# A change to a kernel

A Trainium2 kernel in raw Bass. Each change is traced through the code before it is run; then its result is given, and at the end why.

## The inputs

From the reference program:

~~~python
kernel_name = 'mk_xattn_seq_d2_seqx_r8_a694d0'
~~~

The reference program's inputs, by name, type and shape:

~~~text
x: float32 [16, 256, 128]
ctx_1024: float32 [16, 1601, 128]
mask_BxSxS_ik0: int32 [16, 256, 256]
mask_BxSxS2_if1: int32 [16, 256, 1601]
L0_xattn_sa_wq: float32 [128, 128]
L0_xattn_sa_bq: float32 [128]
L0_xattn_sa_wk: float32 [128, 128]
L0_xattn_sa_bk: float32 [128]
L0_xattn_sa_wv: float32 [128, 128]
L0_xattn_sa_bv: float32 [128]
L0_xattn_sa_wo: float32 [128, 128]
L0_xattn_sa_bo: float32 [128]
L0_xattn_ca_wq: float32 [128, 128]
L0_xattn_ca_bq: float32 [128]
L0_xattn_ca_wk: float32 [128, 128]
L0_xattn_ca_bk: float32 [128]
L0_xattn_ca_wv: float32 [128, 128]
L0_xattn_ca_bv: float32 [128]
L0_xattn_ca_wo: float32 [128, 128]
L0_xattn_ca_bo: float32 [128]
L0_xattn_ln1_g: float32 [128]
L0_xattn_ln1_b: float32 [128]
L0_xattn_ln2_g: float32 [128]
L0_xattn_ln2_b: float32 [128]
L0_xattn_ln3_g: float32 [128]
L0_xattn_ln3_b: float32 [128]
L0_xattn_router_w: float32 [128, 8]
L0_xattn_router_b: float32 [8]
L0_xattn_e_w1: float32 [8, 128, 512]
L0_xattn_e_b1: float32 [8, 512]
L0_xattn_e_w2: float32 [8, 512, 128]
L0_xattn_e_b2: float32 [8, 128]
L1_xattn_norm1_w: float32 [128]
L1_xattn_norm2_w: float32 [128]
L1_xattn_norm3_w: float32 [128]
L1_xattn_sa_wq: float32 [128, 128]
L1_xattn_sa_wk: float32 [128, 128]
L1_xattn_sa_wv: float32 [128, 128]
L1_xattn_sa_wo: float32 [128, 128]
L1_xattn_ca_wq: float32 [128, 128]
L1_xattn_ca_wk: float32 [128, 128]
L1_xattn_ca_wv: float32 [128, 128]
L1_xattn_ca_wo: float32 [128, 128]
L1_xattn_gate_w: float32 [8, 128]
L1_xattn_exp_w1: float32 [8, 512, 128]
L1_xattn_exp_w2: float32 [8, 128, 512]
L1_xattn_sh_w1: float32 [512, 128]
L1_xattn_sh_w2: float32 [128, 512]
~~~

## The kernel

This version passes the check below. Parts that the changes do not touch are left out, as marked.

~~~python
from contextlib import ExitStack
from dataclasses import dataclass, field
import numpy as np
import concourse.bass as bass
from concourse import mybir
F32 = mybir.dt.float32
F32R = mybir.dt.float32r
BF16 = mybir.dt.bfloat16
I32 = mybir.dt.int32
U32 = mybir.dt.uint32
ALU = mybir.AluOpType
ACT = mybir.ActivationFunctionType
AX = mybir.AxisListType.X
B, S, D, SK = 16, 256, 128, 1601
H, HD = 16, 8
P = 128
QT = S // P
HG = 4
NG = H // HG
GR = HG * HD
QROWS = 3 * GR
HP = 32
ROWS = 3 * HD
MROW = ROWS
VW = HD + 1
VCOLS = H * VW
VPAD = HP - VW
E0, E1, FF, TOPK = 8, 8, 512, 2
NF = FF // P
EPS = 1e-5
BIG = 2.0 ** 100
SCALE = float(1.0 / np.sqrt(np.float32(HD)))
# ... lines 33 to 38 stand in the diff
EXPERT_SLOTS = 2
LAST = 2 * B
def spans(n, step):
    return [(a, min(step, n - a)) for a in range(0, n, step)]
def wide(ap, n):
    return ap.unsqueeze(1).to_broadcast([ap.shape[0], n, ap.shape[1]])
@dataclass(eq=False)
class Step:
# ... lines 47 to 56 left out
    batch: object = None
    last: bool = False
    of: dict = field(default_factory=dict)
# ... lines 60 to 71 stand in the diff
A_RING = ("XT", "SS", "WS", "SC", "OPT", "EBT", "EF")
def cost_of(item):
    if isinstance(item, list):
        return sum(cost_of(x) for x in item)
# ... lines 76 to 97 stand in the diff
        while model:
            if id(step) in model.ready:
                return model.ready[id(step)]
            model = model.older
        return 0
# ... lines 103 to 149 stand in the diff
NEAR, AHEAD = 0.05, 30.0
def weave(model, length, *lists):
    queues = []
    for begin, end, steps in lists:
        timed = spaced(steps)
        total, done, queue = sum(cost for _, cost in timed), 0.0, []
        for x, cost in timed:
            place = length * (begin + (end - begin) * (done + cost_of(x) / 2) / total)
# ... lines 158 to 163 left out
    while any(queues):
        soonest = min(queue[-1][0] for queue in queues if queue)
        best = None
        for which, queue in enumerate(queues):
            if not queue or queue[-1][0] > soonest + AHEAD:
                continue
            place, piece = queue[-1]
# ... lines 171 to 174 left out
            idle = sum(trial.add(x) for x in piece)
            if best is None or idle + NEAR * place < best[0]:
                best = idle + NEAR * place, which
        if best is None:
            raise ValueError("steps wait for each other")
        _, piece = queues[best[1]].pop()
        for x in piece:
            model.add(x)
            pending.discard(id(x))
# ... lines 184 to 192 stand in the diff
class Plan:
    def __init__(self):
        self.at = {}
        self.waiting, self.ahead = [], []
        self.model = Model()
    def make(self, kind, needs="", **more):
        step = Step(kind, **more)
        step.of = {name: self.at[name] for name in needs.split() if name in self.at}
        return step
    def put(self, name, *args, **more):
        step = self.make(*args, **more)
        self.at[name] = step
        return step
# ... lines 206 to 223 left out
    def mask(self, p, i, batch):
        load = self.put("words", "ML", p=p, i=i, batch=batch)
# ... lines 226 to 228 left out
    def self_attention(self, l, p):
        out = []
        if l:
            out += [self.put("rms", "RM1", "x_in", l=l, role="s", i=8, p=p),
                    self.put("normed", "RM2", "rms", l=l, role="s", i=8, p=p)]
        xt = self.put("xs", "XT", "normed" if l else "x_in", l=l, role="s", p=p)
# ... lines 235 to 259 stand in the diff
        out.append(self.put("ots", "OT", "ws", l=l, role="s", p=p))
        out.append(self.put("opts", "OPT", "ots", l=l, role="s", p=p))
        out.append(self.put(("mid", p), "OPM", "opts x_in", l=l, role="s", p=p))
        self.at["x_in_read"] = self.at["mid", p]
        mid = self.at["mid", p]
        if l:
            first = self.put("rms", "RM1", l=l, role="s", i=9, p=p)
            first.of["x"] = mid
            out += [first, self.put("normed", "RM2", "rms", l=l, role="s", i=9, p=p)]
        else:
            first = self.put("lns", "LN1", l=l, role="s", i=2, p=p)
            first.of["x"] = mid
            out += [first, self.put("normed", "LN2", "lns", l=l, role="s", i=2, p=p)]
# ... lines 273 to 283 stand in the diff
            out.append(step)
# ... lines 285 to 291 stand in the diff
    def move_keys(self, g):
        return [self.put(("moved", g), "KD", "kl sc", g=g)]
    def maxima(self, l, p, g):
        out = []
        for qt, c, j in ((qt, c, j) for qt in range(QT) for c in range(4) for j in (2, 0)):
# ... lines 297 to 303 stand in the diff
        return out
    def maximum_rows(self, l, p, g):
        return [self.put("nr", "NR", "mc", l=l, p=p, g=g),
                self.put(("nc", g), "NC", "nr", l=l, p=p, g=g)]
    def scores(self, l, p, g, kp, pair):
        kn = P if kp < KP - 1 else SK - 12 * P
        out = self.waiting.pop(0) if self.waiting and (pair or kp != 1) else []
        steps = []
# ... lines 312 to 317 left out
        if pair:
            for kt in key_tiles(sc):
                step = self.make("WV", l=l, p=p, g=g, i=kp, j=kt, kn=kn, last=kt == KT - 1)
# ... lines 321 to 327 left out
    def attention(self, t):
        out = []
        for g in range(NG):
            for kp in range(KP):
# ... lines 332 to 334 left out
                for pair in (0, 2):
                    sums, steps = self.scores(t // B, t % 2, g, kp, pair)
# ... lines 337 to 366 left out
        count = E0 if l == 0 else E1 + 1
# ... lines 368 to 409 left out
    def hidden(self, l, p, e):
        out = []
        for half in range(2):
            step = self.put(("hidden", e), "EF", "xeT", l=l, p=p, i=e, c=half)
            step.of["load"] = self.at["load", 0, e]
            out.append(step)
# ... lines 416 to 426 stand in the diff
        return [step]
# ... lines 428 to 446 stand in the diff
            x.slot = x.i % EXPERT_SLOTS
            x.c = loaded.get((x.j, x.slot), 0)
            loaded[x.j, x.slot] = x.c + 1
# ... lines 450 to 454 left out
        x.of = {k: v for k, v in x.of.items() if v is not None and id(v) in place}
# ... lines 456 to 496 left out
def nth(x):
    return x.n + 1
def in_ring(x):
    return x.ring + 1
# ... lines 501 to 504 left out
def wait_made(engine, M, x):
    if x.kind in D_RING:
        engine.wait_ge(M["d_read"], in_ring(x))
    elif x.kind in A_RING:
        engine.wait_ge(M["a_read"], in_ring(x))
    elif x.kind == "LX":
        engine.wait_ge(M["x_loaded"], 16 * nth(x))
    elif x.kind == "LN2":
        engine.wait_ge(M["ln_scaled"], nth(x))
    elif x.kind == "RM2":
        engine.wait_ge(M["rm_done"], nth(x))
# ... lines 516 to 534 stand in the diff
            for made in x.of.values():
                wait_made(pe, M, made)
            for qt in range(QT):
                last = pe.transpose(tile[:, qt * P:(qt + 1) * P], source[:, qt, :], T["ident"][:])
            last.then_inc(M["a_made"], 1)
# ... lines 540 to 548 stand in the diff
            for kt in range(QT):
                last = pe.matmul(tile[:, kt * VCOLS:(kt + 1) * VCOLS], T["xT_s"][:, kt * P:(kt + 1) * P],
                                 T["w_val"][:, x.l, 0, :], start=True, stop=True)
            last.then_inc(M["d_made"], 1)
        elif x.kind in ("MS", "SS"):
# ... lines 554 to 564 stand in the diff
            for y in scores:
                if y is not x:
                    wait_empty(pe, M, y)
# ... lines 568 to 574 stand in the diff
                    for h in range(2):
                        rows = head_rows(y.j + h, HP)
                        last = pe.matmul(tile[:, h * BANK + half * S:h * BANK + (half + 1) * S],
                                         T["qs"][rows, y.g, some], T["ks"][rows, y.g, :], start=False, stop=half == 1)
                    if half == 1:
# ... lines 580 to 586 stand in the diff
        elif x.kind in ("NS", "NC"):
            if x.kind == "NS":
                maxima = T["nm_s"]
                pe.wait_ge(M["d_read"], in_ring(x.of["ms"]))
            else:
                maxima = T["nm_c"]
                pe.wait_ge(M["maxima_made"], nth(x.of["nr"]))
# ... lines 594 to 606 left out
        elif x.kind in ("MC", "SC"):
            steps = x.beat or [x]
            maxima = [y for y in steps if y.kind == "MC"]
            scores = [y for y in steps if y.kind == "SC"]
            for y in scores:
                if y is not x:
                    wait_empty(pe, M, y)
                if "nc" in y.of:
                    pe.wait_ge(M["d_read"], in_ring(y.of["nc"]))
                if "mask" in y.of:
                    pe.wait_ge(M["masks_made"], nth(y.of["mask"]))
# ... lines 618 to 624 stand in the diff
                    kt = 2 * y.i + half
# ... lines 626 to 638 stand in the diff
                        pe.wait_ge(M["kc_moved", y.g], 16 * MOVES * y.of["moved"].c)
                    for h in range(2):
                        rows = head_rows(y.j + h, HP)
# ... lines 642 to 644 left out
                    last.then_inc(M["d_made"], 1)
        elif x.kind == "WV":
# ... lines 647 to 654 left out
            half = x.j % 2 * S
# ... lines 656 to 679 left out
        elif x.kind == "OPM":
            pe.wait_ge(M["a_read"], in_ring(x.of["opts" if x.role == "s" else "optc"]))
            for qt in range(QT):
                last = pe.matmul(tile[:, qt * D:(qt + 1) * D], T["oT_" + x.role][:, qt * P:(qt + 1) * P],
                                 T["w_out"][:, x.l, int(x.role == "e"), :], start=True, stop=True)
            last.then_inc(M["d_made"], 1)
# ... lines 686 to 699 stand in the diff
            pe.wait_ge(M["a_read"], in_ring(x.of["xeT"]))
            for qt in range(QT):
                last = pe.matmul(tile[:, qt * E0:(qt + 1) * E0], T["xT_e"][:, qt * P:(qt + 1) * P],
                                 T["router"][:, x.l, :], start=True, stop=True)
            last.then_inc(M["d_made"], 1)
        elif x.kind == "EBT":
            pe.wait_ge(M["rt_done"], nth(x.of["comb"]))
            for qt in range(QT):
                last = pe.transpose(tile[0:E0, qt * P:(qt + 1) * P], T["comb"][:, qt, 0:E0], T["ident"][:])
# ... lines 709 to 715 left out
        elif x.kind == "EF":
            load = x.of["load"]
            if x.c == 0:
                pe.wait_ge(M["expert_loaded", 0, load.slot], 16 * (load.c + 1))
            for half in range(2):
                f = 2 * x.c + half
                last = pe.matmul(tile[:, half * S:(half + 1) * S], T["w_in"][load.slot][:, f * P:(f + 1) * P],
                                 T["xT_e"][:], start=True, stop=True)
# ... lines 724 to 751 stand in the diff
            dve.tensor_tensor(T["vs"][:, 0:n].rearrange("p (k v) -> p k v", k=QT),
                              tile[:, 0:n].rearrange("p (k v) -> p k v", k=QT), wide(T["b_val"][:, x.l, 0, :], QT),
# ... lines 754 to 760 stand in the diff
            dve.tensor_tensor(q[:, x.g, :], tile[:, 0:S], q[:, x.g, :].bitcast(F32), ALU.add).then_inc(M["d_read"], 1)
# ... lines 762 to 768 stand in the diff
                mask = T["mcross_q"][x.p][:, x.i, x.k0:x.k0 + CHUNK]
                for h in range(2):
                    some = tile[:, h * BANK:h * BANK + CHUNK]
                    done = dve.tensor_tensor_reduce(some, some, mask, 1.0, -3e38, ALU.add, ALU.max,
                                                    T["chunk_max"][:, x.g % 2, x.i, x.j + h, x.c:x.c + 1])
            done.then_inc(M["d_read"], 1)
        elif x.kind == "NR":
            dve.wait_ge(M["d_read"], in_ring(x.of["mc"]))
            dve.tensor_reduce(T["nm_c"][:].rearrange("p q (j r) -> p q j r", j=HG)[:, :, :, MROW],
                              T["chunk_max"][:, x.g % 2], AX, ALU.max, negate=True).then_inc(M["maxima_made"], 1)
# ... lines 779 to 785 stand in the diff
                              rden[:].unsqueeze(3).to_broadcast([P, QT, H, HD]), ALU.mult).then_inc(M["d_read"], 1)
        elif x.kind == "OPM":
            old, new = (T["x_in"], T["mid"][x.p]) if x.role == "s" else (T["mid"][x.p], T["xe"][x.p])
            for made in ("x_in", "mid"):
                if made in x.of:
                    wait_made(dve, M, x.of[made])
            if "stored" in x.of:
                dve.wait_ge(M["stored"], 16 * nth(x.of["stored"]))
            dve.tensor_tensor(new[:].rearrange("p a d -> p (a d)"), tile[:, 0:QT * D],
                              old[:].rearrange("p a d -> p (a d)"), ALU.add).then_inc(M["d_read"], 1)
        elif x.kind == "LN1":
            value = T["mid"][x.p] if x.role == "s" else T["xe"][x.p]
# ... lines 798 to 807 left out
        elif x.kind == "RM1":
            value = normalized(T, x)
# ... lines 810 to 815 left out
        elif x.kind == "KC":
            high, low = T["k_hi"][:, x.k0:x.k0 + x.kn], T["k_lo"][:, x.k0:x.k0 + x.kn]
            bias = T["b_k"][:, x.l:x.l + 1]
            for made in x.of.values():
                if made.kind == "KD":
                    dve.wait_ge(M["kc_moved", made.g], 16 * MOVES * made.c)
            dve.tensor_scalar(high, tile[:, 0:x.kn], bias, None, ALU.add).then_inc(M["key_high"], 1)
            dve.wait_ge(M["key_high"], nth(x))
# ... lines 824 to 837 stand in the diff
                "p (a b) -> p a b", a=dest.shape[1])
            if "ss" in x.of:
                dve.wait_ge(M["a_made"], in_ring(x.of["ss"]))
            dve.wait_ge(M["words_loaded"], 16 * nth(x.of["words"]))
            dve.tensor_scalar(dest, view, 0, -BIG, ALU.is_equal, ALU.mult).then_inc(M["masks_made"], 1)
        elif x.kind in ("RT", "R2", "R3"):
# ... lines 844 to 854 left out
                    dve.tensor_copy(lg[:], logits).then_inc(M["d_read"], 1)
# ... lines 856 to 873 left out
            if x.kind == "R3":
# ... lines 875 to 888 left out
                    rt.mark(dve.tensor_scalar(T["comb"][:, qt, 0:E0], T["iota"][:], idxf[:, qt, 1:2],
                                              gate[:, qt, 1:2], ALU.is_equal, ALU.mult))
                dve.wait_ge(rt.sem, rt.n)
                dve.tensor_tensor(T["comb"][:, :, 0:E0], T["comb"][:, :, 0:E0], T["pick"][:],
                                  ALU.add).then_inc(M["rt_done"], 1)
        elif x.kind == "EBM":
            flat = T["xe"][x.p][:].rearrange("p a d -> p (a d)")
            wait_made(dve, M, x.of["xe"])
            dve.tensor_tensor(flat, tile[:, 0:QT * D], flat, ALU.add).then_inc(M["d_read"], 1)
# ... lines 898 to 924 stand in the diff
            n = S * len(key_tiles(x))
            act.activation(probs_of(T, x)[0:x.kn, x.j, 0:n], tile[0:x.kn, 0:n], ACT.Exp,
                           scale=SCALE).then_inc(M["a_read"], 1)
# ... lines 928 to 941 left out
        elif x.kind == "EF" and x.l == 0:
            for half in range(2):
                f = 2 * x.c + half
                done = act.activation(T["hidden"][x.i % 2][:, f, :], tile[:, half * S:(half + 1) * S], ACT.Gelu,
                                      bias=T["b_hid"][:, x.i, f:f + 1])
            done.then_inc(M["a_read"], 1)
        elif x.kind == "EF":
            act.activation(T["hidden"][x.i % 2][:, 2 * x.c:2 * x.c + 2, :].rearrange("p a b -> p (a b)"), tile[:],
                           ACT.Tanh, scale=0.5).then_inc(M["a_read"], 1)
def normalized(T, x):
    if x.l == 0:
        return T["mid"][x.p] if x.role == "s" else T["xe"][x.p]
    return T["x_in"] if x.i == 8 else T["mid"][x.p] if x.i == 9 else T["xe"][x.p]
def pool_program(pool, T, M, order):
# ... lines 956 to 971 stand in the diff
            for made in x.of.values():
                if made is not turned:
                    wait_made(pool, M, made)
            pool.wait_ge(M["a_made"], in_ring(turned))
            pool.tensor_tensor(value[:], value[:], wide(T["rows"][:, row, :], QT),
                               ALU.add).then_inc(M["bias_added"], 1)
        elif x.kind == "LN1":
            pool.wait_ge(M["ln_var"], nth(x))
            pool.tensor_tensor(T["rstd_" + x.role][:], T["mean_var_" + x.role][:, :, 1], T["halves"][:],
                               ALU.pow).then_inc(M["ln_root"], 1)
        elif x.kind == "LN2":
            value = normalized(T, x)
# ... lines 984 to 989 left out
            scaled.mark(pool.tensor_tensor(value[:], value[:], wide(T["rows"][:, x.i, :], QT), ALU.mult))
            pool.wait_ge(scaled.sem, scaled.n)
            pool.tensor_tensor(value[:], value[:], wide(T["rows"][:, x.i + 1, :], QT),
                               ALU.add).then_inc(M["ln_scaled"], 1)
# ... lines 994 to 997 left out
        elif x.kind == "RM2":
            value, tmp, rstd = normalized(T, x), T["tmp_" + x.role], T["rstd_" + x.role]
# ... lines 1000 to 1004 left out
            pool.tensor_tensor(tmp[:], tmp[:], wide(T["rows"][:, x.i, :], QT), ALU.mult).then_inc(M["rm_done"], 1)
# ... lines 1006 to 1049 left out
    for kind, name in (("LX", "x_loaded"), ("CL", "ctx_loaded"), ("ML", "words_loaded"), ("ST", "stored")):
        count = sum(x.kind == kind for x in order)
# ... lines 1052 to 1073 left out
def program(ctx, nc, t, out):
    pe, dve, act, pool, sp = nc.tensor, nc.vector, nc.scalar, nc.gpsimd, nc.sync
    def sb(name, shape, dtype=F32):
        return ctx.enter_context(nc.sbuf_tensor(name, shape, dtype))
    def psum(name, shape):
        return ctx.enter_context(nc.psum_tensor(name, shape, F32))
    def pair(name, shape, dtype=F32):
        return [sb(f"{name}{n}", shape, dtype) for n in range(2)]
    T = {
        "ident": sb("ident", [P, P]), "ident_b": sb("ident_b", [P, P], BF16), "iota": sb("iota", [P, E0]),
        "causal_q": sb("causal_q", [P, QT, S], BF16), "causal_k": sb("causal_k", [P, QT, S], BF16),
        "w_pad": sb("w_pad", [P, 2, 3, NG, P]), "b_pad": sb("b_pad", [P, 2, 3, NG]),
        "low_rows": sb("low_rows", [P, 2]), "w_key": sb("w_key", [P, 2, D]), "w_val": sb("w_val", [P, 2, 2, VCOLS]),
        "w_out": sb("w_out", [P, 2, 2, D]), "b_k": sb("b_k", [P, 2]), "b_val": sb("b_val", [P, 2, 2, VCOLS]),
        "rows": sb("rows", [P, 11, D]), "router": sb("router", [P, 2, E0]), "router_b": sb("router_b", [P, E0]),
        "b_hid": sb("b_hid", [P, E0, NF]), "b_eo": sb("b_eo", [E0, D]), "halves": sb("halves", [P, 2]),
        "ctxT": sb("ctxT", [P, SK]), "k_hi": sb("k_hi", [P, SK], F32R), "k_lo": sb("k_lo", [P, SK], F32R),
        "mask_words": sb("mask_words", [P, SK], I32), "kc": sb("kc", [P, NG, SK], F32R),
        "vc": pair("vc", [P, KT * VCOLS + VPAD]), "vs": sb("vs", [P, QT * VCOLS + VPAD]),
        "qs": sb("qs", [P, NG, S], F32R), "ks": sb("ks", [P, NG, S], F32R), "qc": pair("qc", [P, NG, S], F32R),
        "q_sum": pair("q_sum", [P, NG, S]), "q_high": sb("q_high", [P, NG, S], F32R),
# ... lines 1095 to 1101 left out
        "x_in": sb("x_in", [P, QT, D]), "mid": pair("mid", [P, QT, D]), "xe": pair("xe", [P, QT, D]),
        "xT_s": sb("xT_s", [P, S]), "xT_c": sb("xT_c", [P, S]), "xT_e": sb("xT_e", [P, S]),
        "tmp_s": sb("tmp_s", [P, QT, D]), "tmp_e": sb("tmp_e", [P, QT, D]), "oT_s": sb("oT_s", [P, S]),
# ... lines 1105 to 1111 stand in the diff
        T["stats_" + role] = sb("stats_" + role, [P, QT, 6])
        T["mean_var_" + role] = sb("mean_var_" + role, [P, QT, 2])
        T["rstd_" + role] = sb("rstd_" + role, [P, QT])
        T["rden_" + role] = sb("rden_" + role, [P, QT, H])
    M = {name: ctx.enter_context(nc.semaphore(name)) for name in NAMES + ("stored",)}
    for g in range(NG):
        M["kc_moved", g] = ctx.enter_context(nc.semaphore(f"kc_moved{g}"))
    for n in range(EXPERT_SLOTS):
        for part in range(2):
            M["expert_loaded", part, n] = ctx.enter_context(nc.semaphore(f"expert_loaded{part}{n}"))
# ... lines 1122 to 1131 left out
    for tile in (T["b_pad"], T["low_rows"], T["w_pad"], T["nm_s"], T["nm_c"]):
        dve.memset(tile[:], 0.0)
    dve.memset(T["vs"][:], 0.0)
    for values in T["vc"]:
# ... lines 1136 to 1142 left out
    dve.tensor_copy(T["ident_b"][:], T["ident"][:])
# ... lines 1144 to 1206 left out
        return np.repeat(w.reshape(D, NG, 1, GR), 3, axis=2).reshape(D, NG, QROWS)
# ... lines 1208 to 1261 left out
~~~

## The check

Each version is built for the chip and then run in the instruction-level simulator with its race detector on. The run must end, and the outputs must be finite and agree with the reference within bounds. A version can fail by a data race, a semaphore race, a deadlock, NaN or inf, wrong values, a read of memory that it has not written, or a refusal by the build. The simulator fills memory that was never written with NaN and refuses most reads of bytes that still belong to an earlier tile.

## Change 1, to the kernel above

~~~diff
--- before.py
+++ after.py
@@ -33,6 +33,7 @@
 KT = 13
 KP = 7
 BANK = 512
+KEYS = 401
 CHUNK = 404
 LEAD = 2
 CHUNKS = (0, 399, 798, 1197)
@@ -60,12 +61,13 @@
     n: int = 0
     ring: int = 0
     slot: int = 0
-    prior: object = None
+    banks: list = field(default_factory=list)
+    priors: list = field(default_factory=list)
     beat: list = field(default_factory=list)
     led: bool = False
-COST = {"SC": 0.2, "WV": 0.42, "MC": 0.1, "MS": 0.8, "SS": 0.35, "WS": 0.85, "QP": 1.75, "KC": 1.6, "VC": 1.4,
-        "EF": 0.87, "ES": 1.8, "OT": 0.9, "OPT": 0.45, "OPM": 0.3, "XT": 0.45, "EBT": 0.3, "EBM": 0.3, "RT": 0.2,
-        "NC": 0.45, "NS": 0.45, "SV": 0.5}
+COST = {"SC": 0.16, "WV": 0.47, "MC": 0.06, "MS": 0.8, "SS": 0.35, "WS": 0.9, "QP": 0.9, "KC": 0.7, "VC": 0.75,
+        "EF": 0.87, "ES": 0.9, "OT": 0.9, "OPT": 0.3, "OPM": 0.45, "XT": 0.3, "EBT": 0.3, "EBM": 0.45, "RT": 0.2,
+        "NC": 0.3, "NS": 0.3, "SV": 0.55}
 LATER = {"XT": 1.5, "RM1": 1.5, "LN1": 1.5, "RM2": 3.5, "LN2": 4.0, "OT": 2.0, "OPT": 1.5, "OPM": 1.0, "RT": 3.0,
          "R2": 3.0, "R3": 3.0, "EBT": 1.5, "EBM": 1.0, "NS": 1.5, "ML": 8.0}
 D_RING = ("QP", "SV", "MS", "NS", "MC", "NC", "OT", "OPM", "KC", "VC", "RT", "EBM", "ES")
@@ -76,22 +78,26 @@
     return item.k0 if item.kind == "PAUSE" else COST.get(item.kind, 0.05)
 def spaced(steps):
     return [(x, cost_of(x) + (0 if isinstance(x, list) else LATER.get(x.kind, 0))) for x in steps]
-DRAIN = {"QP": 1.3, "KC": 2.65, "VC": 1.0, "SV": 0.5, "MS": 1.2, "NS": 0.45, "NC": 0.45, "MC": (1.0, 1.4), "OT": 0.9,
-         "OPM": 0.45, "RT": (1.2, 1.6), "EBM": 0.45, "ES": 0.6, "SC": 0.6, "SS": 0.6, "WS": 0.4, "XT": 0.4, "OPT": 0.4,
-         "EF": (0.9, 0.6), "EBT": 0.3, "NR": 0.3, "LN1": 1.0, "RM1": 0.7, "MK": 1.2, "R2": 1.8, "R3": 1.5, "LN2": 2.7,
-         "RM2": 1.6, "RS": 0.8}
-FILL = {"QP": 1.9, "KC": 1.65, "VC": 1.6, "SV": 0.6, "MS": 0.75, "NS": 0.45, "NC": 0.45, "MC": 0.33, "OT": 1.0, "OPM": 0.5,
-        "RT": 0.5, "EBM": 0.6, "ES": 1.95, "SC": (0.25, 0.53), "SS": 0.45, "WS": 1.1, "XT": 0.45, "OPT": 0.45, "EF": 1.0,
-        "EBT": 0.3, "WV": 0.33, "LX": 3.0, "CL": 8.0, "KD": 10.0, "ML": 8.0, "EL": 4.0, "ST": 3.0}
-HOP, TABLE, SPLIT = 0.12, 1.3, 3.6
+DVE_US = {"QP": 0.62, "KC": 0.98, "VC": 0.52, "SV": 0.37, "MS": 1.14, "NS": 0.33, "NC": 0.33, "MC": (0.92, 1.07), "OT": 0.9,
+          "OPM": 0.34, "RT": (0.6, 1.4), "EBM": 0.34, "ES": 0.31, "NR": 0.2, "LN1": 1.0, "RM1": 0.7, "MK": 0.8, "R2": 1.8,
+          "R3": 1.6}
+ACT_US = {"SC": 0.495, "SS": 0.495, "WS": 0.29, "XT": 0.29, "OPT": 0.29, "EF": (0.72, 0.5), "EBT": 0.27, "WV": 0.29}
+POOL_US = {"LN2": 3.1, "RM2": 1.5, "RS": 0.75}
+FILL = {"QP": 0.87, "KC": 0.68, "VC": 0.74, "SV": 0.5, "MS": 0.8, "NS": 0.22, "NC": 0.22, "MC": 0.06, "OT": 0.9,
+        "OPM": 0.43, "RT": 0.1, "EBM": 0.43, "ES": 0.9, "SC": (0.16, 0.43), "SS": 0.35, "WS": 0.87, "XT": 0.22, "OPT": 0.22,
+        "EF": 0.87, "EBT": 0.2, "WV": 0.43, "LX": 3.0, "CL": 8.0, "KD": 10.0, "ML": 8.0, "EL": 4.0, "ST": 3.0}
+SHAPES = {"SC": ("FR", "R"), "MC": "RR", "MS": "FR", "SS": "FR", "WV": "CC", "WS": "CC"}
+PE_OUT, IN_PE, PASS, TURN, TABLE, SPLIT = 0.2, 0.13, 0.1, 0.1, 1.3, 2.1
+PAIRS = ("MS", "MC", "OT")
+BANKS = 7
 BY_READER = {"OPM": ("x_in", "mid", "stored"), "EBM": ("xe",), "ES": ("xe", "comb"), "MC": ("mask",)}
-LENGTH = (145, 165)
+LENGTH = (145, 160)
 class Model:
     def __init__(self, other=None):
         self.pe, self.dve, self.act, self.pool = (other.pe, other.dve, other.act, other.pool) if other else (0, 0, 0, 0)
-        self.d, self.a = (list(other.d), list(other.a)) if other else ([0, 0], [0, 0, 0])
-        self.table = other.table if other else ACT.Exp
-        self.splits = list(other.splits) if other else [0, 0]
+        self.banks = list(other.banks) if other else [0] * BANKS
+        self.table, self.shape = (other.table, other.shape) if other else (ACT.Exp, "F")
+        self.splits = list(other.splits) if other else [0] * 4
         self.ready, self.older = {}, other
     def when(self, step):
         model = self
@@ -103,47 +109,69 @@
     def cost(self, table, x):
         us = table.get(x.kind, 0.05)
         return us[x.l] if isinstance(us, tuple) else us
+    def place(self, x):
+        banks = self.banks
+        before = x.beat[:x.beat.index(x)] if x.beat else []
+        taken = {n for y in before if y.kind != "MC" for n in y.banks}
+        if x.kind in PAIRS:
+            pairs = [n for n in range(BANKS // 2) if not taken & {2 * n, 2 * n + 1}]
+            pair = min(pairs, key=lambda n: max(banks[2 * n], banks[2 * n + 1]))
+            return [2 * pair, 2 * pair + 1]
+        def spoils(n):
+            other = n ^ 1
+            return max(0, self.pe - banks[other]) if other < BANKS else 0
+        return [min((n for n in range(BANKS) if n not in taken), key=lambda n: (max(self.pe, banks[n]), spoils(n)))]
     def add(self, x):
         by_reader = BY_READER.get(x.kind, ())
         first = max([self.when(y) for n, y in x.of.items() if y is not None and n not in by_reader], default=0)
         second = max([self.when(y) for n, y in x.of.items() if y is not None and n in by_reader], default=0)
-        drain = self.cost(DRAIN, x)
         if x.kind in D_RING or x.kind in A_RING or x.kind == "WV":
-            ring = self.d if x.kind in D_RING else self.a if x.kind in A_RING else [0]
-            begin = max(self.pe, first, ring[0])
+            x.banks = [] if x.kind == "WV" else self.place(x)
+            begin = max([self.pe, first] + [self.banks[n] for n in x.banks])
             idle = begin - self.pe
+            shapes = SHAPES.get(x.kind, "FF")
+            shapes = shapes[x.l] if isinstance(shapes, tuple) else shapes
+            begin += TURN if shapes[0] != self.shape else 0
+            begin += TURN if shapes[0] != shapes[-1] and x.kind in ("MS", "SC") else 0
+            self.shape = shapes[-1]
             self.pe = begin + self.cost(FILL, x)
+            made = self.pe + PE_OUT
             if x.kind in D_RING:
                 second = max(second, self.splits[0]) if x.kind == "QP" else second
-                idle += max(0, second - max(self.dve, self.pe))
-                self.dve = done = max(self.dve, self.pe + HOP, second) + drain
-                self.d = [self.d[1], done + HOP]
+                idle += max(0, second - max(self.dve, made))
+                self.dve = max(self.dve, made, second) + self.cost(DVE_US, x)
+                done = self.dve + PASS
+                for n in x.banks:
+                    self.banks[n] = done + IN_PE
                 if x.kind == "QP":
-                    self.pool = done = max(self.pool, done + HOP) + SPLIT
-                    self.splits = [self.splits[1], done + HOP]
+                    self.pool = done = max(self.pool, done) + SPLIT
+                    self.splits = self.splits[1:] + [done]
             elif x.kind in A_RING:
                 table = ACT.Gelu if x.kind == "EF" and x.l == 0 else ACT.Exp
+                drain = self.cost(ACT_US, x)
                 if x.kind in ("EF", "SC", "SS") and table != self.table:
                     drain, self.table = drain + TABLE, table
-                self.act = done = max(self.act, self.pe + HOP) + drain
-                self.a = self.a[1:] + [done + HOP]
+                self.act = max(self.act, made) + drain
+                done = self.act + PASS
                 if x.kind == "EF" and x.l == 1:
-                    self.dve = done = max(self.dve, done + HOP) + 0.65
-                    self.a[-1] = done + HOP
+                    self.dve = max(self.dve, done) + 0.6
+                    done = self.dve + PASS
+                self.banks[x.banks[0]] = done + IN_PE
             else:
                 done = self.pe
                 if x.last:
-                    self.act = done = max(self.act, done + HOP) + 0.4
-            self.ready[id(x)] = done + HOP
+                    self.act = max(self.act, made) + self.cost(ACT_US, x)
+                    done = self.act + PASS
+            self.ready[id(x)] = done + IN_PE
             return idle
-        if x.kind in ("LN2", "RM2", "RS"):
-            self.pool = max(self.pool, self.pe, first) + drain
-            self.ready[id(x)] = self.pool + HOP
+        if x.kind in POOL_US:
+            self.pool = max(self.pool, self.pe, first) + self.cost(POOL_US, x)
+            self.ready[id(x)] = self.pool + IN_PE
             return 0
-        if x.kind in DRAIN:
+        if x.kind in DVE_US:
             idle = max(0, first - max(self.dve, self.pe))
-            self.dve = max(self.dve, self.pe, first) + drain
-            self.ready[id(x)] = self.dve + HOP + (0.9 if x.kind in ("LN1", "RM1") else 0)
+            self.dve = max(self.dve, first) + self.cost(DVE_US, x)
+            self.ready[id(x)] = self.dve + IN_PE + (0.9 if x.kind in ("LN1", "RM1") else 0)
             return idle
         self.ready[id(x)] = max(self.pe, first) + self.cost(FILL, x)
         return 0
@@ -184,9 +212,8 @@
         out += piece
     return out
 def beat_of(steps):
-    steps[0].beat = steps
-    for x in steps[1:]:
-        x.led = True
+    for n, x in enumerate(steps):
+        x.beat, x.led = steps, n > 0
     return steps
 def key_tiles(x):
     return [2 * x.i, 2 * x.i + 1] if not x.last else [2 * x.i]
@@ -235,25 +262,27 @@
         out.append(xt)
         if not l:
             out.append(self.put("x_in", "RS", "xs x_in", l=l, role="s", p=p))
-        out.append(self.put("qs", "QP", "xs", l=l, i=0, p=p))
-        out.append(self.put("ks", "QP", "xs", l=l, i=1, p=p))
+        for c in range(2):
+            out.append(self.put(("qs", c), "QP", "xs", l=l, i=0, c=c, p=p))
+            out.append(self.put(("ks", c), "QP", "xs", l=l, i=1, c=c, p=p))
         out.append(self.put("vs", "SV", "xs", l=l, p=p))
         out += self.pause(5.0)
         for g in range(NG + 1):
             for pair in (2, 0):
                 steps = []
                 if g < NG:
-                    steps.append(self.put("ms", "MS", "qs ks", l=l, p=p, g=g, j=pair))
+                    steps.append(self.put("ms", "MS", l=l, p=p, g=g, j=pair))
+                    steps[0].of.update(qs=self.at["qs", g // 2], ks=self.at["ks", g // 2])
                     if l:
                         steps[0].of["mself"] = self.at["mself"]
                 if g:
                     for j in (2 - pair, 3 - pair):
-                        steps.append(self.put("ss", "SS", "ks", l=l, p=p, g=g - 1, j=j))
+                        steps.append(self.put("ss", "SS", l=l, p=p, g=g - 1, j=j))
                         steps[-1].of["ns"] = self.at["ns", g - 1]
                 out.append(beat_of(steps))
             out += self.pause(1.5)
             if g < NG:
-                out.append(self.put(("ns", g), "NS", "ms qs", l=l, p=p, g=g))
+                out.append(self.put(("ns", g), "NS", "ms", l=l, p=p, g=g))
             if g:
                 out.append(self.put("ws", "WS", "ss vs", l=l, p=p, g=g - 1))
         out += self.pause(1.5)
@@ -273,11 +302,12 @@
         out.append(self.put("xc", "XT", "normed", l=l, role="c", p=p))
         if not l:
             out.append(self.put(("mid", p), "RS", "xc normed", l=l, role="c", p=p))
-        out.append(self.put(("qc", p), "QP", "xc", l=l, i=2, p=p))
+        for c in range(2):
+            out.append(self.put(("qc", p, c), "QP", "xc", l=l, i=2, c=c, p=p))
         return out
     def keys(self, l, p):
         out = []
-        for c, (k0, kn) in enumerate(spans(SK, 2 * BANK)):
+        for c, (k0, kn) in enumerate(spans(SK, KEYS)):
             step = self.put("kl", "KC", "ctx", l=l, c=c, k0=k0, kn=kn, p=p)
             if c == 0:
                 step.of.update({("moved", g): self.at.get(("moved", g)) for g in range(NG)})
@@ -285,7 +315,7 @@
         return out
     def values(self, l, p):
         out = []
-        for i in (0, 6, 12):
+        for i in range(0, KT, 3):
             out.append(self.put(("vc", p), "VC", "ctx", l=l, i=i, last=i == 12, p=p))
         self.at["ctx_read"] = out[-1]
         return out
@@ -297,7 +327,7 @@
             k0 = CHUNKS[c]
             step = self.put("mc", "MC", l=l, p=p, g=g, i=qt, j=j, c=c, k0=k0)
             if not out:
-                step.of["q"] = self.at.get(("qc", p))
+                step.of["q"] = self.at.get(("qc", p, g // 2))
                 step.of["moved"] = self.at.get(("moved", g))
                 step.of["mask"] = self.at.get(("mcross", p))
             out.append(step)
@@ -416,11 +446,16 @@
         self.at["free", 0, e % EXPERT_SLOTS] = step
         return out
     def expert_out(self, l, p, e):
-        step = self.make("ES", "xe comb", l=l, p=p, i=e)
-        step.of["hidden"] = self.at["hidden", e]
-        step.of["load"] = self.at["load", 1, e]
+        out = []
+        for c in range(QT):
+            step = self.make("ES", "comb", l=l, p=p, i=e, c=c)
+            step.of["xe"] = self.at["sum", c] if e else self.at["xe"]
+            step.of["hidden"] = self.at["hidden", e]
+            step.of["load"] = self.at["load", 1, e]
+            self.at["sum", c] = step
+            out.append(step)
         self.at["xe"] = self.at["free", 1, e % EXPERT_SLOTS] = step
-        return [step]
+        return out
     def load_expert(self, l, e, part):
         step = self.put(("load", part, e), "EL", l=l, i=e, j=part)
         step.of["free"] = self.at.get(("free", part, e % EXPERT_SLOTS))
@@ -428,19 +463,19 @@
     def store(self, p, batch):
         return [self.put(("stored", p), "ST", "xe", p=p, batch=batch)]
 def numbered(order):
-    of_kind, rings = {}, {"d": [], "a": []}
-    slots = {"d": 2, "a": 3}
+    of_kind, count, users = {}, {"d": 0, "a": 0}, {}
     moved, loaded, groups, tanhs = {}, {}, 0, 0
     place = {id(x): i for i, x in enumerate(order)}
     for x in order:
         x.n = of_kind.get(x.kind, 0)
         of_kind[x.kind] = x.n + 1
-        ring = "d" if x.kind in D_RING else "a" if x.kind in A_RING else None
-        if ring:
-            before, size = rings[ring], slots[ring]
-            x.ring, x.slot = len(before), len(before) % size
-            x.prior = before[-size] if len(before) >= size else None
-            before.append(x)
+        if x.banks:
+            reader = "d" if x.kind in D_RING else "a"
+            x.ring, count[reader] = count[reader], count[reader] + 1
+            x.priors = [users[n] for n in x.banks if n in users]
+            if len(x.priors) == 2 and (x.priors[0].kind in D_RING) == (x.priors[1].kind in D_RING):
+                x.priors = [max(x.priors, key=in_ring)]
+            users.update((n, x) for n in x.banks)
         if x.kind == "KD":
             x.c = moved[x.g] = moved.get(x.g, 0) + 1
         elif x.kind == "EL":
@@ -516,19 +551,21 @@
     elif x.kind == "RS":
         engine.wait_ge(M["bias_added"], nth(x))
 def wait_empty(pe, M, x):
-    if x.prior:
-        pe.wait_ge(M["d_read" if x.kind in D_RING else "a_read"], in_ring(x.prior))
-        if x.prior.kind == "EF" and x.prior.l == 1:
-            pe.wait_ge(M["silu_done"], x.prior.j + 1)
-    return x.slot
+    for prior in x.priors:
+        pe.wait_ge(M["d_read" if prior.kind in D_RING else "a_read"], in_ring(prior))
+        if prior.kind == "EF" and prior.l == 1:
+            pe.wait_ge(M["silu_done"], prior.j + 1)
+def tile_of(T, x):
+    n = x.banks[0]
+    whole = T["banks"][n // 2]
+    return whole[:] if len(x.banks) == 2 else whole[:, n % 2 * BANK:(n % 2 + 1) * BANK]
 def tensor_program(pe, T, M, order):
     for x in order:
         if x.led:
             continue
-        if x.kind in D_RING:
-            tile = T["d"][wait_empty(pe, M, x)]
-        elif x.kind in A_RING:
-            tile = T["a"][wait_empty(pe, M, x)]
+        if x.banks:
+            wait_empty(pe, M, x)
+            tile = tile_of(T, x)
         if x.kind == "XT":
             source = {"s": T["tmp_s"] if x.l else T["x_in"], "c": T["tmp_s"] if x.l else T["mid"][x.p],
                       "e": T["tmp_e"] if x.l else T["xe"][x.p]}[x.role]
@@ -540,9 +577,9 @@
         elif x.kind == "QP":
             source = T["xT_c" if x.i == 2 else "xT_s"]
             pe.wait_ge(M["a_read"], in_ring(x.of["xc" if x.i == 2 else "xs"]))
-            for g in range(NG):
-                last = pe.matmul(tile[:, g * S:(g + 1) * S], T["w_pad"][:, x.l, x.i, g, :], source[:], start=True,
-                                 stop=True)
+            for n in range(2):
+                last = pe.matmul(tile[:, n * S:(n + 1) * S], T["w_pad"][:, x.l, x.i, 2 * x.c + n, :], source[:],
+                                 start=True, stop=True)
             last.then_inc(M["d_made"], 1)
         elif x.kind == "SV":
             pe.wait_ge(M["a_read"], in_ring(x.of["xs"]))
@@ -554,11 +591,11 @@
             maxima = [y for y in x.beat if y.kind == "MS"]
             scores = [y for y in x.beat if y.kind == "SS"]
             for y in maxima:
-                if y.g == 0 and y.j == 2:
+                if y.g % 2 == 0 and y.j == 2:
                     pe.wait_ge(M["q_made"], nth(y.of["qs"]))
                     pe.wait_ge(M["q_made"], nth(y.of["ks"]))
-                    if "mself" in y.of:
-                        pe.wait_ge(M["masks_made"], nth(y.of["mself"]))
+                if y.g == 0 and y.j == 2 and "mself" in y.of:
+                    pe.wait_ge(M["masks_made"], nth(y.of["mself"]))
                 mask = (T["mself_q"] if y.l else T["causal_q"])[:].rearrange("p a b -> p (a b)")
                 for h in range(2):
                     pe.matmul(tile[:, h * BANK:(h + 1) * BANK], T["ident_b"][:], mask, start=True, stop=False)
@@ -568,7 +605,7 @@
                 if y.j == 0:
                     pe.wait_ge(M["d_read"], in_ring(y.of["ns"]))
                 mask = (T["mself_k"] if y.l else T["causal_k"])[:].rearrange("p a b -> p (a b)")
-                pe.matmul(T["a"][y.slot][:], T["ident_b"][:], mask, start=True, stop=False)
+                pe.matmul(tile_of(T, y), T["ident_b"][:], mask, start=True, stop=False)
             for half in range(2):
                 some = slice(half * P, (half + 1) * P)
                 for y in maxima:
@@ -580,7 +617,7 @@
                         last.then_inc(M["d_made"], 1)
                 for y in scores:
                     rows = head_rows(y.j, HP)
-                    last = pe.matmul(T["a"][y.slot][:, half * S:(half + 1) * S], T["ks"][rows, y.g, some],
+                    last = pe.matmul(tile_of(T, y)[:, half * S:(half + 1) * S], T["ks"][rows, y.g, some],
                                      T["qs"][rows, y.g, :], start=False, stop=half == 1)
                     if half == 1:
                         last.then_inc(M["a_made"], 1)
@@ -618,7 +655,7 @@
                 if y.l:
                     n = len(key_tiles(y))
                     mask = T["mcross_k"][y.p][0:y.kn, 2 * y.i:2 * y.i + n, :].rearrange("p a b -> p (a b)")
-                    pe.matmul(T["a"][y.slot][0:y.kn, 0:n * S], T["ident_b"][0:y.kn, 0:y.kn], mask, start=True,
+                    pe.matmul(tile_of(T, y)[0:y.kn, 0:n * S], T["ident_b"][0:y.kn, 0:y.kn], mask, start=True,
                               stop=False)
             for half in range(2):
                 for y in scores:
@@ -626,13 +663,15 @@
                     if kt not in key_tiles(y):
                         continue
                     rows, ends = head_rows(y.j, HP), kt == key_tiles(y)[-1]
-                    last = pe.matmul(T["a"][y.slot][0:y.kn, half * S:(half + 1) * S],
+                    last = pe.matmul(tile_of(T, y)[0:y.kn, half * S:(half + 1) * S],
                                      T["kc"][rows, y.g, kt * P:kt * P + y.kn], T["qc"][y.p][rows, y.g, :],
                                      start=not y.l, stop=not y.l or ends)
                     if ends:
                         last.then_inc(M["a_made"], 1)
                 for y in maxima[half:half + 1]:
-                    d = T["d"][wait_empty(pe, M, y) if y is not x else y.slot]
+                    if y is not x:
+                        wait_empty(pe, M, y)
+                    d = tile_of(T, y)
                     if "q" in y.of:
                         pe.wait_ge(M["q_made"], nth(y.of["q"]))
                     if "moved" in y.of:
@@ -686,14 +725,11 @@
         elif x.kind == "KC":
             if "ctx" in x.of:
                 pe.wait_ge(M["ctx_loaded"], 16 * nth(x.of["ctx"]))
-            for k0, kn in spans(x.kn, BANK):
-                last = pe.matmul(tile[:, k0:k0 + kn], T["w_key"][:, x.l, :], T["ctxT"][:, x.k0 + k0:x.k0 + k0 + kn],
-                                 start=True, stop=True)
-            last.then_inc(M["d_made"], 1)
+            pe.matmul(tile[:, 0:x.kn], T["w_key"][:, x.l, :], T["ctxT"][:, x.k0:x.k0 + x.kn], start=True,
+                      stop=True).then_inc(M["d_made"], 1)
         elif x.kind == "VC":
-            for n, (k0, kn) in enumerate(spans(SK, P)[x.i:x.i + 6]):
-                at = n // 3 * BANK + n % 3 * VCOLS
-                last = pe.matmul(tile[0:kn, at:at + VCOLS], T["ctxT"][:, k0:k0 + kn], T["w_val"][:, x.l, 1, :],
+            for n, (k0, kn) in enumerate(spans(SK, P)[x.i:x.i + 3]):
+                last = pe.matmul(tile[0:kn, n * VCOLS:(n + 1) * VCOLS], T["ctxT"][:, k0:k0 + kn], T["w_val"][:, x.l, 1, :],
                                  start=True, stop=True)
             last.then_inc(M["d_made"], 1)
         elif x.kind == "RT":
@@ -724,28 +760,30 @@
             last.then_inc(M["a_made"], 1)
         elif x.kind == "ES":
             load, hid = x.of["load"], T["hidden"][x.i % 2]
-            pe.wait_ge(M["expert_loaded", 1, load.slot], 16 * (load.c + 1))
-            if x.l == 0:
-                pe.wait_ge(M["a_read"], in_ring(x.of["hidden"]))
-            else:
-                pe.wait_ge(M["silu_done"], x.of["hidden"].j + 1)
-            for qt in range(QT):
-                for f in range(NF):
-                    last = pe.matmul(tile[:, qt * D:(qt + 1) * D], hid[:, f, qt * P:(qt + 1) * P],
-                                     T["w_back"][load.slot][:, f * D:(f + 1) * D], start=f == 0, stop=f == NF - 1)
+            if x.c == 0:
+                pe.wait_ge(M["expert_loaded", 1, load.slot], 16 * (load.c + 1))
+                if x.l == 0:
+                    pe.wait_ge(M["a_read"], in_ring(x.of["hidden"]))
+                else:
+                    pe.wait_ge(M["silu_done"], x.of["hidden"].j + 1)
+            for f in range(NF):
+                last = pe.matmul(tile[:, 0:D], hid[:, f, x.c * P:(x.c + 1) * P],
+                                 T["w_back"][load.slot][:, f * D:(f + 1) * D], start=f == 0, stop=f == NF - 1)
             last.then_inc(M["d_made"], 1)
+def sum_of(T, x):
+    return T["q_sum"][x.n % 4 // 2][:, 2 * (x.n % 2):2 * (x.n % 2) + 2, :]
 def vector_program(dve, T, M, order):
     ln, rt = Count(M["ln_step"]), Count(M["rt_step"])
     for x in order:
-        tile = T["d"][x.slot] if x.kind in D_RING else None
+        tile = tile_of(T, x) if x.kind in D_RING else None
         rows = T["rows"]
         if x.kind in D_RING:
             dve.wait_ge(M["d_made"], in_ring(x))
         if x.kind == "QP":
-            if x.n >= 2:
-                dve.wait_ge(M["q_made"], x.n - 1)
-            dve.tensor_tensor(T["q_sum"][x.n % 2][:], tile[:].rearrange("p (g s) -> p g s", g=NG),
-                              T["b_pad"][:, x.l, x.i, :].unsqueeze(2).to_broadcast([P, NG, S]),
+            if x.n >= 4:
+                dve.wait_ge(M["q_made"], x.n - 3)
+            dve.tensor_tensor(sum_of(T, x), tile.rearrange("p (g s) -> p g s", g=2),
+                              T["b_pad"][:, x.l, x.i, 2 * x.c:2 * x.c + 2].unsqueeze(2).to_broadcast([P, 2, S]),
                               ALU.add).then_inc(M["d_read"], 1)
         elif x.kind == "SV":
             n = QT * VCOLS
@@ -754,7 +792,7 @@
                               ALU.add).then_inc(M["d_read"], 1)
         elif x.kind == "MS":
             maxima = T["nm_s"][:].rearrange("p q (j r) -> p j q r", j=HG)
-            dve.tensor_reduce(maxima[:, x.j:x.j + 2, :, MROW], tile[:].rearrange("p (h q k) -> p h q k", h=2, q=QT),
+            dve.tensor_reduce(maxima[:, x.j:x.j + 2, :, MROW], tile.rearrange("p (h q k) -> p h q k", h=2, q=QT),
                               AX, ALU.max, negate=True).then_inc(M["d_read"], 1)
         elif x.kind in ("NS", "NC"):
             q = T["qs"] if x.kind == "NS" else T["qc"][x.p]
@@ -762,7 +800,7 @@
         elif x.kind == "MC":
             if x.l == 0:
                 done = dve.tensor_reduce(T["chunk_max"][:, x.g % 2, x.i, x.j:x.j + 2, x.c],
-                                         tile[:].rearrange("p (h n) -> p h n", h=2)[:, :, 0:CHUNK], AX, ALU.max)
+                                         tile.rearrange("p (h n) -> p h n", h=2)[:, :, 0:CHUNK], AX, ALU.max)
             else:
                 if "mask" in x.of:
                     dve.wait_ge(M["masks_made"], nth(x.of["mask"]))
@@ -779,7 +817,7 @@
         elif x.kind == "OT":
             tmp = T["tmp_" + x.role]
             rden = T["rden_" + x.role]
-            by_head = tile[:].rearrange("p (q h c) -> p q h c", q=QT, h=H)
+            by_head = tile.rearrange("p (q h c) -> p q h c", q=QT, h=H)
             dve.reciprocal(rden[:], by_head[:, :, :, HD]).then_inc(M["rows_inverted"], 1)
             dve.wait_ge(M["rows_inverted"], nth(x))
             dve.tensor_tensor(tmp[:].rearrange("p q (h c) -> p q h c", h=H), by_head[:, :, :, 0:HD],
@@ -824,14 +862,12 @@
             dve.scalar_tensor_tensor(out=low, in0=tile[:, 0:x.kn], scalar=bias, in1=high.bitcast(F32), op0=ALU.add,
                                      op1=ALU.subtract).then_inc(M["d_read"], 1)
         elif x.kind == "VC":
-            some = spans(SK, P)[x.i:x.i + 6]
-            kn, banks = some[0][1], 2 if len(some) > 1 else 1
-            w = len(some) // banks
-            values = T["vc"][x.p][0:kn, x.i * VCOLS:(x.i + len(some)) * VCOLS]
-            made = tile[0:kn, :].rearrange("p (b n) -> p b n", b=2)[:, 0:banks, 0:w * VCOLS]
-            bias = T["b_val"][0:kn, x.l, 1, :].unsqueeze(1).unsqueeze(1).to_broadcast([kn, banks, w, VCOLS])
-            dve.tensor_tensor(values.rearrange("p (b k v) -> p b k v", b=banks, k=w),
-                              made.rearrange("p b (k v) -> p b k v", k=w), bias, ALU.add).then_inc(M["d_read"], 1)
+            some = spans(SK, P)[x.i:x.i + 3]
+            kn, w = some[0][1], len(some)
+            values = T["vc"][x.p][0:kn, x.i * VCOLS:(x.i + w) * VCOLS]
+            dve.tensor_tensor(values.rearrange("p (k v) -> p k v", k=w),
+                              tile[0:kn, 0:w * VCOLS].rearrange("p (k v) -> p k v", k=w),
+                              wide(T["b_val"][0:kn, x.l, 1, :], w), ALU.add).then_inc(M["d_read"], 1)
         elif x.kind == "MK":
             dest = mask_tile(T, x)
             view = T["mask_words"][0:dest.shape[0], 0:dest.shape[1] * dest.shape[2]].rearrange(
@@ -898,27 +934,25 @@
         elif x.kind == "EF" and x.l == 1:
             some = T["hidden"][x.i % 2][:, 2 * x.c:2 * x.c + 2, :].rearrange("p a b -> p (a b)")
             dve.wait_ge(M["a_read"], in_ring(x))
-            dve.scalar_tensor_tensor(out=some, in0=some, scalar=1.0, in1=T["a"][x.slot][:], op0=ALU.add,
+            dve.scalar_tensor_tensor(out=some, in0=some, scalar=1.0, in1=tile_of(T, x), op0=ALU.add,
                                      op1=ALU.mult).then_inc(M["silu_done"], 1)
         elif x.kind == "ES":
             value = T["xe"][x.p]
             wait_made(dve, M, x.of["xe"])
-            if x.i == 0:
+            if x.i == x.c == 0:
                 dve.wait_ge(M["rt_done"], nth(x.of["comb"]))
-            for qt in range(QT):
-                done = dve.scalar_tensor_tensor(
-                    out=value[:, qt, :], in0=tile[:, qt * D:(qt + 1) * D], scalar=T["comb"][:, qt, x.i:x.i + 1],
-                    in1=value[:, qt, :], op0=ALU.mult, op1=ALU.add)
-            done.then_inc(M["d_read"], 1)
+            dve.scalar_tensor_tensor(
+                out=value[:, x.c, :], in0=tile[:, 0:D], scalar=T["comb"][:, x.c, x.i:x.i + 1], in1=value[:, x.c, :],
+                op0=ALU.mult, op1=ALU.add).then_inc(M["d_read"], 1)
 def scalar_program(act, T, M, order):
     for x in order:
-        tile = T["a"][x.slot] if x.kind in A_RING else None
+        tile = tile_of(T, x) if x.kind in A_RING else None
         if x.kind in A_RING:
             act.wait_ge(M["a_made"], in_ring(x))
         if x.kind == "XT":
             act.activation(T["xT_" + x.role][:], tile[:, 0:S], ACT.Copy).then_inc(M["a_read"], 1)
         elif x.kind == "SS":
-            act.activation(T["probs_s"][:, x.j, :], tile[:], ACT.Exp, scale=SCALE).then_inc(M["a_read"], 1)
+            act.activation(T["probs_s"][:, x.j, :], tile, ACT.Exp, scale=SCALE).then_inc(M["a_read"], 1)
         elif x.kind == "WS":
             act.activation(T["o_s"][:, x.g, :], tile[:, 0:S], ACT.Copy).then_inc(M["a_read"], 1)
         elif x.kind == "SC":
@@ -956,16 +990,16 @@
     scaled = Count(M["scaled"])
     for x in order:
         if x.kind == "QP":
-            dest = T["qs"] if x.i == 0 else T["ks"] if x.i == 1 else T["qc"][x.p]
-            q_sum = T["q_sum"][x.n % 2]
+            whole = T["qs"] if x.i == 0 else T["ks"] if x.i == 1 else T["qc"][x.p]
+            dest, q_sum = whole[:, 2 * x.c:2 * x.c + 2, :], sum_of(T, x)
+            q_high = T["q_high"][:, 2 * (x.n % 2):2 * (x.n % 2) + 2, :]
             pool.wait_ge(M["d_read"], in_ring(x))
-            if x.n:
-                pool.wait_ge(M["q_made"], x.n)
-            pool.tensor_scalar(T["q_high"][:], q_sum[:], T["low_rows"][:, int(x.i == 1):int(x.i == 1) + 1], 1.0,
+            if x.n >= 2:
+                pool.wait_ge(M["q_made"], x.n - 1)
+            pool.tensor_scalar(q_high, q_sum, T["low_rows"][:, int(x.i == 1):int(x.i == 1) + 1], 1.0,
                                ALU.mult, ALU.mult).then_inc(M["qx_split"], 1)
             pool.wait_ge(M["qx_split"], nth(x))
-            pool.tensor_tensor(dest[:], q_sum[:], T["q_high"][:].bitcast(F32),
-                               ALU.subtract).then_inc(M["q_made"], 1)
+            pool.tensor_tensor(dest, q_sum, q_high.bitcast(F32), ALU.subtract).then_inc(M["q_made"], 1)
         elif x.kind == "RS":
             value, row = (T["x_in"], 0) if x.role == "s" else (T["mid"][x.p], 1)
             turned = x.of["xs" if x.role == "s" else "xc"]
@@ -1105,7 +1139,7 @@
         "oT_e": sb("oT_e", [P, S]), "lg": sb("lg", [P, QT, E0]), "top": sb("top", [P, QT, 8]),
         "idx": sb("idx", [P, QT, 8], U32), "idxf": sb("idxf", [P, QT, 8]), "gate": sb("gate", [P, QT, 4]),
         "pick": sb("pick", [P, QT, E0]), "comb": sb("comb", [P, QT, E0 + 1]), "combT": sb("combT", [E0, S]),
-        "d": [psum(f"d{n}", [P, 2 * BANK]) for n in range(2)], "a": [psum(f"a{n}", [P, BANK]) for n in range(3)],
+        "banks": [psum(f"b{n}", [P, (2 if n < 3 else 1) * BANK]) for n in range(4)],
         "sums": psum("sums", [P, BANK]),
     }
     for role in "se":
~~~

### Trace

1. The hunks in order.
 - Constants: `KEYS = 401` is new. `Step.prior` becomes `banks` and `priors`, and the cost tables are changed.
 - `Model`: two rings of PSUM slots become seven banks, and `place` picks one bank, or an aligned pair for MS, MC and OT.
 - `beat_of`: every member now holds the beat.
 - QP: split into `c` 0 and 1, with two groups each. KC: chunks of 401 keys. VC: three key tiles per step. ES: one step per `qt`.
 - `numbered`: ring counts are now per reader, and `priors` comes from `users`. `wait_empty` loops over `priors`.
 - Tensor, vector, scalar and pool programs: `tile_of`, `sum_of`, halves of `q_high`, new waits on `q_made`.
 - PSUM: tensors of 2, 2, 2 and 1 banks, plus `sums`.

2. PSUM space. The sizes are 2+2+2+1+1 = 8 banks, exactly the eight of 2 KiB per partition that the Trainium skill gives for PSUM. `tile_of` for bank 6 picks `banks[3]`, columns 0:512, within a tensor of 512. Bank 5 picks `banks[2]`, columns 512:1024. No output crosses a bank.

3. QP. `sum_of` gives, for n = 0,1,2,3: tensors 0,0,1,1, halves 0,1,0,1. For n = 4 the slot of n = 0 returns, and DVE waits `q_made >= n - 3` = 1, which is pool finishing n = 0. `q_high` has two halves. For n = 2 pool waits `n - 1` = 1, again n = 0. At n = 7 the waits are 4 and 6, covering n = 3 and n = 5. The shapes [P,2,S] agree on both sides.

4. Does the first read of groups 2 and 3 wait for `c` = 1? MS waits on `q_made` when `y.g % 2 == 0 and y.j == 2`. The pair order is (2, 0), so g = 0 and g = 2 wait first, with `self.at["qs", g // 2]`. NS lost `qs`, but its DVE read of `qs` follows PE's NS matmul. PE issues that after waiting for `ms` in `d_read`, and MS waited on `q_made`. For cross attention, `("qc", p, g // 2)` is attached to the first MC of each g. Covered.

5. KC. `spans(1601, 401)` gives 401, 401, 401, 398, at starts 0, 401, 802, 1203. All fit in 512 fp32. The last put is still `kl`, and DVE runs the chunks in order, so a wait on the last `d_read` covers the low halves and the high halves before them.

6. VC. i = 0, 3, 6, 9, 12. VCOLS = 16*9 = 144, so 3*144 = 432 columns fit. At i = 12 only one span is left, with kn = 65 and w = 1. The view and `wide(..., w)` match. All tiles before it have kn = 128.

7. ES. For e = 0 both steps take `self.at["xe"]`, which is reassigned only after the loop. For e > 0 each takes `("sum", c)`. PE skips the load wait at c = 1, but it was taken at c = 0 earlier in the same queue. `free` is c = 1, the last reader. The DVE `rt_done` wait at `x.i == x.c == 0` comes before c = 1.

8. Beats. Can a score in the beat wait for a member not yet issued? With MS first, `taken` includes its pair, so SS never lands there. `taken` leaves out MC banks, so a second MC may reuse the first's pair. It waits in `for y in maxima[half:half + 1]`, after the first was issued. An SC placed after an MC in the list could take the MC's bank, and the up-front wait would hang. The lines that form that beat are left out; no conclusion rests on them.

9. Are all the bank readers waited for? `d_read` and `a_read` are in order per engine, so one prior per reader engine would suffice if the semaphore covered the last read. EF in layer 1 is the exception. ACT reads the bank for Tanh and raises `a_read`; then DVE reads the same bank as `in1=tile_of(T, x)` and raises `silu_done`. So `wait_empty` adds `silu_done` for a prior of kind EF.

10. `numbered` prunes two priors: `if ... (x.priors[0].kind in D_RING) == (x.priors[1].kind in D_RING): x.priors = [max(x.priors, key=in_ring)]`. Both EF and SC are outside D_RING. Take EF on bank 2 with a ring 40, SC on bank 3 with a ring 42, then an MC on banks [2, 3]. The priors are [EF, SC], and the max is SC. PE waits only `a_read >= 43`. The EF prior is gone, and with it `silu_done >= j + 1`. `a_read >= 43` proves that Tanh of EF ended, not that DVE read bank 2.

11. Does that layout occur? `place` breaks ties with `spoils(n)`: a free bank whose partner is still busy has spoil 0, so it is preferred. An EF bank stays busy in the model until its DVE work ends, so an SC in that window is drawn to its partner. Layer 1 has 9 experts with two EF steps each per tile, beside 4*16 = 64 MC steps and many SC steps. A later MC takes the pair whose later bank is free soonest.

12. Could another wait order it? The ES of the same expert waits on `silu_done`, but it need not stand between EF and that MC. A `d_read` wait for a DVE step after the EF would also do. When the other two pairs hold MCs issued after the EF, PE has not necessarily waited for either. The model's times make an actual overlap less likely, but a modelled time is no semaphore. DVE's silu and PE's mask matmul (`start=True`) on one bank then have no order. Two engines on one bank × quadrant is also the PSUM collision that the Trainium skill warns about.

13. Remaining: two D priors, or two EF priors, prune safely, since the later one implies the earlier. A D and an A prior are both kept. A single-bank user after EF keeps its wait.

14. Weighing. Queries, keys, values and ES close. The dropped `silu_done` wait in the pair pruning is a real hole, reached if the layer-1 schedule puts an SC beside an EF before an MC or OT with no covering DVE wait. Over 16 batches and two tiles each, that seems likely. The expected failure is a data race on a PSUM bank; the possible hang in step 8 hangs on unseen lines.

Verdict before the run: it fails with a data race (chance of passing: 36 in 100).

### Result

The version failed with a data race.

~~~text
PsumBankConflict: PSUM bank conflict (core 0): PE WRITE(b2) and the earlier DVE READ(b2) both use PSUM bank 4, partitions 0-31, and nothing orders them: the earlier instruction is DVE instruction #3211 and engine PE is only synchronized with DVE instructions through #3210.
Prior Instruction I-49244 : DVE TensorScalarPtr wait:S[a_read]>=2671 out=[dt.float32@hidden0_set+512:[[1024, 128], [1, 512]]] in=[dt.float32@hidden0_set+512:[[1024, 128], [1, 512]], 1, dt.float32@b2_set:[[1024, 128], [1, 512]]] op0=AluOpType.add reverse0=False op1=AluOpType.mult reverse1=False apply_transpose=False is_tensor_scalar_addr=False is_scalar_tensor_tensor=True is_tensor_tensor_scan=False negate_second_output=False  update:S[silu_done]++1
Current Instruction I-22555 :  PE Matmult wait:S[a_read]>=2673 out=[dt.float32@b2_set:[[1024, 128], [1, 404]]] in=[dt.float32r@kc_set+413058:[[6404, 32], [1, 404]], dt.float32r@qc1_set+66176:[[1024, 32], [1, 128]]] start_tensor_calc=True stop_tensor_calc=True tile_size=(32, 128) tile_position=(64, 0) 
~~~

## Trying a fix

Step 10 found this. DVE's `a_read>=2671` marks the layer-1 EF, ring 2670, in b2 (bank 4). PE's MC write waits only `a_read>=2673`, ring 2672, the survivor of `max(x.priors, key=in_ring)`. The pruning must retain an earlier layer-1 EF, so that `wait_empty` adds its `silu_done` wait.

~~~diff
--- before.py
+++ after.py
@@ -475,5 +475,6 @@
             x.priors = [users[n] for n in x.banks if n in users]
             if len(x.priors) == 2 and (x.priors[0].kind in D_RING) == (x.priors[1].kind in D_RING):
-                x.priors = [max(x.priors, key=in_ring)]
+                last = max(x.priors, key=in_ring)
+                x.priors = [y for y in x.priors if y is not last and y.kind == "EF" and y.l == 1] + [last]
             users.update((n, x) for n in x.banks)
         if x.kind == "KD":
~~~

PE now waits for `silu_done` of the dropped EF as well as `a_read` of the later prior, so DVE's read of bank 4 precedes the MC write. The added wait concerns an EF earlier in the order, so it should bring no cycle, and no space is added. Remaining risks are a later fault in layer 1 that this race hid, and the unseen beat order of step 8; the run already got through layer 0. Chance of passing: 86 in 100.

The patched version passed the check.

The run confirms that the kept layer-1 EF prior closes the race and that no hang or second fault was hidden behind it; the patched version was not run on a chip. The patch cures the fault. Its surplus is small: the earlier EF's own `a_read` wait, which the later prior's count already implies, and, where both priors are layer-1 EFs, the earlier one's `silu_done` wait as well. All pairs without an earlier layer-1 EF prune as the change intended, nothing of the change is given up, and the printed code shows no other place to mend.

## Why change 1 failed

The rule comes from the code: a wait covers only the reads that are ordered before the increments it counts. ACT's `a_read` comes before DVE's read of the EF bank, so it cannot cover that read. Before the change each slot had one prior, and `wait_empty` added `M["silu_done"], x.prior.j + 1` for it, so no reader could be lost. On a chip, the Trainium skill's PSUM page says, a TensorE write and a VectorE read on one bank × quadrant at once raise `PSUM_COLLISION` and corrupt reads.

The trace in hindsight. The forecast before the first run was right. Step 10 decided it, with the very pruning line and the right mechanism; step 9 had named the second reader. Step 12 is false at "PE's mask matmul" for an MC: a layer-1 MC gets its mask from DVE in `tensor_tensor_reduce`, and the blamed matmul reads `kc` and `qc1`.

The result settles the doubt of steps 11 and 12: the layout occurs with no covering DVE wait. Step 14's "likely" was a guess from the counts and tie-breaking of step 11. Its "two tiles each" fits layer 1 badly: `self.scores(t // B, t % 2, g, kp, pair)` with `LAST = 2 * B` points to one pass per batch and layer, so layer 1 has 16, and `t % 2` only picks the buffer.

Step 8's possible hang rested on left-out lines; the patched version has the same `place` and ran to the end, so no such hang arises in its schedule.

To carry over. When a change merges several waits for earlier users of PSUM banks into the latest one, check that its semaphore covers every reader of every dropped user. A bank read first by ACT and then by DVE needs a wait that covers the DVE read, for example on the semaphore that this read raises, or on one that a later DVE step raises.
